# A change to a kernel

A Trainium2 kernel in Tile for eight cores. Each change is traced through the code before it is run; then its result is given, and at the end why.

## The inputs

From the reference program:

~~~python
kernel_name = 'mk_xattn_ffn_d1_seqx_r2_6991c6'
~~~

The reference program's inputs, by name, type and shape, before any split over the cores:

~~~text
x: bfloat16 [4, 1024, 512]
ctx_1024: bfloat16 [4, 1024, 512]
L0_xattn_Wq: bfloat16 [512, 512]
L0_xattn_bq: bfloat16 [512]
L0_xattn_Wk: bfloat16 [512, 512]
L0_xattn_bk: bfloat16 [512]
L0_xattn_Wv: bfloat16 [512, 512]
L0_xattn_bv: bfloat16 [512]
L0_xattn_Wo: bfloat16 [512, 512]
L0_xattn_bo: bfloat16 [512]
L0_ffn_clip_x: bfloat16 [1]
L0_ffn_clip_down: bfloat16 [1]
L0_ffn_w_gate: bfloat16 [1408, 512]
L0_ffn_w_up: bfloat16 [1408, 512]
L0_ffn_w_down: bfloat16 [512, 1408]
~~~

## The kernel

This version passes the check below.

~~~python
import ml_dtypes
import numpy as np
import concourse.bass as bass
import concourse.tile as tile
from concourse import mybir
from concourse.libnrt import (
    PhysicalAddress,
    get_dma_mask_from_physical,
    logical_to_physical_core_id,
)
F32 = mybir.dt.float32
BF16 = mybir.dt.bfloat16
I8 = mybir.dt.int8
ALU = mybir.AluOpType
ACTF = mybir.ActivationFunctionType
AX = mybir.AxisListType
I32 = mybir.dt.int32
BIG = 1.0e25
ENG = mybir.EngineType
D = 512
H = 16
DH = 32
SCALE = DH ** -0.5
NI = 11
NPBF = ml_dtypes.bfloat16
def input_shard_spec():
    b = ("core_a", "core_b")
    e = ("core_a", "core_b", "hbm")
    return {
        "x": (b, None, None),
        "ctx_1024": (b, None, None),
        "L0_ffn_w_down": (e, None),
    }
def kernel(tc, ins, outs):
    nc = tc.nc
    out = outs[0]
    x, ctx = ins["x"], ins["ctx_1024"]
    group = [list(range(8))]
    def core_target(arm, rank):
        base = arm.logical - arm.logical % 8
        phys = logical_to_physical_core_id(base + rank, arm.node_id_4, trn_type="TRN2")
        pa = PhysicalAddress.from_phys(phys, node_id=arm.node_id_4)
        mask = get_dma_mask_from_physical(int(arm) % 128, phys)
        return pa, mask
    pid = nc.partition_id()
    par = pid % 2
    from contextlib import ExitStack
    with ExitStack() as es:
        sb = es.enter_context(tc.sbuf_pool(name="sb", bufs=1))
        dr = None
        def T(shape, dt, name, **kw):
            return sb.tile(shape, dt, name=name, **kw)
        kT_own = T([128, 4, 512], BF16, "kT_own")
        kT_par = T([128, 4, 512], BF16, "kT_par")
        v_own = T([128, 4, H, DH + 1], BF16, "v_own")
        v_par = T([128, 4, H, DH + 1], BF16, "v_par")
        wgu_all = T([128, 8, 3, 4, 128], BF16, "wgu_all")
        wd_all = T([128, 8, NI, 64], BF16, "wd_all")
        mx1_all = T([1, 8, 1], F32, "mx1_all")
        mx2_all = T([1, 8, 1], F32, "mx2_all")
        outg = [T([128, 8, 512], BF16, f"outg{t}") for t in range(4)]
        chunks = [(0, 0, 256), (0, 256, 512), (1, 0, 256), (1, 256, 512), (2, 0, 256), (2, 256, 512), (3, 0, 256), (3, 256, 512)]
        cc = es.enter_context(
            tc.collective(
                replica_groups=group,
                shared_outs=[kT_par[:], v_par[:], wgu_all[:], wd_all[:], mx1_all[:], mx2_all[:]]
                + [o[:] for o in outg],
                sems=7 + len(chunks),
            )
        )
        s_k0, s_k1, s_v, s_wgu, s_wd, s_m1, s_m2, *s_out = cc.sems
        c_in = T([128, 4, D], BF16, "c_in")
        x_in = T([128, 4, D], BF16, "x_in")
        cv = ctx[0].rearrange("(s p h) d -> h p s d", h=2, p=128)
        xv = x[0].rearrange("(s p h) d -> h p s d", h=2, p=128)
        wts = {}
        def load_w(n, eng):
            w = T([128, 4, D], BF16, n, tag=n)
            eng.dma_start(out=w[:], in_=ins["L0_xattn_" + n][:, :].rearrange("(k p) n -> p k n", p=128))
            wts[n] = w
        id_d = nc.inline_tensor(np.eye(128, dtype=np.float32).astype(NPBF), name="id_tab")
        warm = T([128, 512], BF16, "warm")
        nc.vector.memset(warm[:], 0.0)
        idf_d = nc.inline_tensor(np.eye(128, dtype=np.float32), name="idf_tab")
        ident = T([128, 128], BF16, "ident")
        bqT = T([128, 4], BF16, "bqT")
        bkT = T([128, 4], BF16, "bkT")
        bv_b = T([128, D], BF16, "bv_b")
        bo_b = T([128, D], BF16, "bo_b")
        wg_in = T([128, 3, D], BF16, "wg_in")
        wd_in = T([64, 128 * NI], BF16, "wd_in")
        clipv = T([128, 2], BF16, "clipv")
        mask = T([128, 2, 128], BF16, "mask")
        identf = T([128, 128], F32, "identf")
        wk = wts["Wk"] = T([128, 4, D], BF16, "Wk", tag="Wk")
        wk_src = ins["L0_xattn_Wk"][:, :].rearrange("(k p) n -> p k n", p=128)
        with tc.manual_schedule(engines={ENG.SP, ENG.Activation}):
            for arm in tc.SwitchCoreId([ENG.SP, ENG.Activation], n=512):
                hh = arm.logical % 2
                nc.scalar.dma_start(out=ident[:], in_=id_d[:, :])
                for q0 in (0, 2):
                    nc.sync.dma_start(out=c_in[:, q0 : q0 + 2], in_=cv[hh, :, q0 : q0 + 2])
                nc.scalar.dma_start(out=wk[:, :, 0:256], in_=wk_src[:, :, 0:256])
                for q0 in (0, 2):
                    nc.sync.dma_start(out=x_in[:, q0 : q0 + 2], in_=xv[hh, :, q0 : q0 + 2])
            nc.scalar.dma_start(out=wk[:, :, 256:512], in_=wk_src[:, :, 256:512])
            nc.sync.dma_start(out=bkT[:], in_=ins["L0_xattn_bk"][:].rearrange("(g p) -> p g", p=128))
            load_w("Wv", nc.sync)
            nc.sync.dma_start(out=bv_b[:], in_=ins["L0_xattn_bv"][:].unsqueeze(0).broadcast_to([128, D]))
            load_w("Wq", nc.sync)
            nc.sync.dma_start(out=bqT[:], in_=ins["L0_xattn_bq"][:].rearrange("(g p) -> p g", p=128))
        wo_in = wts["Wo"] = T([128, 4, D], BF16, "Wo", tag="Wo")
        def late_loads():
            nc.sync.dma_start(out=wd_in[:], in_=ins["L0_ffn_w_down"][:, :])
            for arm in tc.SwitchCoreId([ENG.SP], n=512):
                rk = arm.logical % 8
                r6 = rk % 6
                for m, n, r0 in ((0, "L0_ffn_w_gate", 128 * rk), (1, "L0_ffn_w_up", 128 * rk),
                                 (2, "L0_ffn_w_gate" if r6 < 3 else "L0_ffn_w_up", 1024 + 128 * (r6 % 3))):
                    nc.sync.dma_start(out=wg_in[:, m], in_=ins[n][r0 : r0 + 128, :])
            nc.sync.dma_start(out=wo_in[:], in_=ins["L0_xattn_Wo"][:, :].rearrange("(k p) n -> p k n", p=128))
            nc.sync.dma_start(out=bo_b[:], in_=ins["L0_xattn_bo"][:].unsqueeze(0).broadcast_to([128, D]))
            nc.sync.dma_start(out=clipv[:, 0:1], in_=ins["L0_ffn_clip_x"][:].unsqueeze(0).broadcast_to([128, 1]))
            nc.sync.dma_start(out=clipv[:, 1:2], in_=ins["L0_ffn_clip_down"][:].unsqueeze(0).broadcast_to([128, 1]))
            mk = np.zeros((2, 128, 2, 128), np.float32)
            for hh in range(2):
                for ti, kh in enumerate((hh, 1 - hh)):
                    kk = kh + 2 * np.arange(128)[:, None]
                    qq = hh + 2 * np.arange(128)[None, :]
                    mk[hh, :, ti, :] = (qq >= kk)
            mk_d = nc.inline_tensor(mk.reshape(2, 128, 256).astype(NPBF), name="mk_tab")
            nc.sync.dma_start(
                out=mask[:].rearrange("p t q -> p (t q)"),
                in_=mk_d[:, :, :][bass.ds(par, 1)].rearrange("o p q -> (o p) q"),
            )
            nc.sync.dma_start(out=identf[:], in_=idf_d[:, :])
        ones1 = T([1, 128], F32, "ones1")
        nc.vector.memset(ones1[:], 1.0)
        ones1b = T([1, 128], BF16, "ones1b")
        nc.vector.memset(ones1b[:], 1.0)
        onesp = T([128, 1], F32, "onesp")
        nc.vector.memset(onesp[:], 1.0)
        mhalf = T([128, 4], F32, "mhalf")
        nc.vector.memset(mhalf[:], -0.5)
        psA = ExitStack()
        psS = psA.enter_context(tc.psum_pool(name="psS", bufs=2))
        psN = psA.enter_context(tc.psum_pool(name="psN", bufs=2))
        psP = psA.enter_context(tc.psum_pool(name="psP", bufs=2))
        qp = es.enter_context(tc.sbuf_pool(name="qp", bufs=2))
        frA = ExitStack()
        pb = frA.enter_context(tc.sbuf_pool(name="pb", bufs=8))
        def pp(shape, dt):
            return psP.tile(shape, dt, name="pp", tag="pp")
        nacc = [0]
        def pa(shape, dt):
            nacc[0] += 1
            return pp(shape, dt) if nacc[0] % 2 else psN.tile(shape, dt, name="acc", tag="acc")
        def transp(src_blocks, dst, evac, alloc=None):
            pt = (alloc or pp)([128, 4, 128], BF16)
            for k, s in enumerate(src_blocks):
                nc.tensor.transpose(pt[:, k, :], s, ident[:])
            evac(dst, pt[:])
        def ev_dve(dst, src):
            nc.vector.tensor_copy(out=dst, in_=src)
        def ev_act(dst, src):
            nc.scalar.copy(out=dst, in_=src)
        def partner_send(dst, src, sem):
            for arm in tc.SwitchCoreId([ENG.Pool], n=512):
                r = arm.logical % 8
                pa, msk = core_target(arm, r ^ 1)
                cc.remote_dma(dst, src, remote_sem=sem, pid=pa.pnc, routing_id=pa.rid, dma_engine_mask=msk)
        def ln_rs(mv, rs, t0, nt, pfx):
            ve = T([128, 4], F32, pfx + f"_ve{t0}")
            nc.vector.tensor_scalar(out=ve[:, t0 : t0 + nt], in0=mv[:, t0 : t0 + nt, 1], scalar1=1e-5, scalar2=None, op0=ALU.add)
            nc.gpsimd.tensor_tensor(out=rs[:, t0 : t0 + nt], in0=ve[:, t0 : t0 + nt], in1=mhalf[:, t0 : t0 + nt], op=ALU.pow)
        cT = T([128, 4, 512], BF16, "cT")
        mv1 = T([128, 4, 2], F32, "mv1")
        rs1 = T([128, 4], F32, "rs1")
        st1 = T([128, 4, 6], F32, "st1")
        xn = T([128, 4, D], BF16, "xn")
        xnT = T([128, 4, 512], BF16, "xnT")
        qbd = T([128, 4, H, 128], BF16, "qbd")
        xres = T([128, 4, D], F32, "xres")
        bkf = T([128, 4], F32, "bkf")
        bqf = T([128, 4], F32, "bqf")
        sig = T([128, 2], F32, "sig")
        kTs = (kT_own, kT_par)
        vs = (v_own, v_par)
        rd_all = T([128, 4, H], F32, "rd_all")
        x1 = xres
        st2 = T([128, 4, 6], F32, "st2")
        mv2 = T([128, 4, 2], F32, "mv2")
        rs2 = T([128, 4], F32, "rs2")
        xn2 = T([128, 4, D], BF16, "xn2", tag="Wv")
        xnT2 = T([128, 4, 512], BF16, "xnT2", tag="Wk")
        pm1 = T([128, 5], F32, "pm1")
        def k_proj(m):
            pk = pp([128, 512], F32) if m >= 2 else psS.tile([128, 512], F32, name="sc", tag="sc")
            for k in range(4):
                nc.tensor.matmul(pk[:], lhsT=wts["Wk"][:, k, 128 * m : 128 * m + 128], rhs=cT[:, k, :],
                                 start=(k == 0), stop=(k == 3))
            nc.scalar.activation(out=kT_own[:, m, :], in_=pk[:], func=ACTF.Identity, bias=bkf[:, m : m + 1])
        def k_send(m, sem):
            partner_send(kT_par[:, m : m + 2], kT_own[:, m : m + 2], sem)
            cc.wait_inc(sem, 16, acquire=[kT_par[:, m : m + 2]])
        def q_proj(m):
            pq = pp([128, 512], F32)
            for k in range(4):
                nc.tensor.matmul(pq[:], lhsT=wts["Wq"][:, k, 128 * m : 128 * m + 128], rhs=xnT[:, k, :],
                                 start=(k == 0), stop=(k == 3))
            qT = qp.tile([128, 4, 128], BF16, name="qT", tag="qT")
            nc.scalar.activation(out=qT[:], in_=pq[:].rearrange("p (t q) -> p t q", q=128), func=ACTF.Identity,
                                 bias=bqf[:, m : m + 1])
            for j in range(4):
                r = slice(32 * j, 32 * j + 32)
                nc.vector.tensor_copy(out=qbd[r, :, 4 * m + j, :], in_=qT[r])
        def v_proj(t, alloc=None):
            pv_ = (alloc or pp)([128, 512], F32)
            for k in range(4):
                nc.tensor.matmul(pv_[:], lhsT=cT[:, k, 128 * t : 128 * t + 128], rhs=wts["Wv"][:, k, :],
                                 start=(k == 0), stop=(k == 3))
            nc.vector.tensor_tensor(out=v_own[:, t, :, 0:DH], in0=pv_[:].rearrange("p (h d) -> p h d", d=DH),
                                    in1=bv_b[:].rearrange("p (h d) -> p h d", d=DH), op=ALU.add)
        def v_send():
            partner_send(v_par[:], v_own[:], s_v)
            cc.wait_inc(s_v, 16, acquire=[v_par[:]])
        units = []
        for hf in range(2):
            units += [(s, g, s) for s in range(3) for g in (2 * hf, 2 * hf + 1)]
        units += [(3, g, s) for g in range(4) for s in (3, 0, 1, 2)]
        NU = len(units)
        Ps, accs, a_t = {}, {}, {}
        def scores(i):
            qt, g, seg = units[i]
            sc = psS.tile([128, 2, 4, 128], F32, name="sc", tag="sc")
            for ti in range(2):
                nc.tensor.matmul(sc[:, ti], lhsT=kTs[ti][:, g, 128 * seg : 128 * seg + 128], rhs=qbd[:, qt, 4 * g : 4 * g + 4, :],
                                 start=True, stop=True)
            P = pb.tile([128, 2, 4, 128], BF16, name="P", tag="P")
            nc.scalar.activation(out=P[:], in_=sc[:], func=ACTF.Exp, scale=SCALE)
            if qt == 3 and seg == 3:
                nc.gpsimd.tensor_tensor(out=P[:], in0=P[:], in1=mask[:].unsqueeze(2).broadcast_to([128, 2, 4, 128]), op=ALU.mult)
            Ps[i] = P
        pv_order = list(range(12))
        for b in range(12, NU, 4):
            pv_order += [b + 1, b, b + 2, b + 3]
        def norm(qt, h0, h1):
            rd = rd_all[:, qt, h0:h1]
            o = accs[0][:, h0 % 8 : h0 % 8 + h1 - h0]
            nc.vector.reciprocal(out=rd, in_=o[:, :, DH])
            nc.vector.tensor_tensor(out=a_t[qt][:, 32 * h0 : 32 * h1].rearrange("p (h d) -> p h d", d=DH),
                                    in0=o[:, :, 0:DH], in1=rd.unsqueeze(2).broadcast_to([128, h1 - h0, DH]), op=ALU.mult)
        def pv(n):
            i = pv_order[n]
            P = Ps.pop(i)
            qt, g, seg = units[i]
            first = qt < 3 or n % 4 == 0
            last = qt < 3 or n % 4 == 3
            if g % 2 == 0 and first:
                accs[0] = psN.tile([128, 8, DH + 1], F32, name="acc", tag="acc")
            acc = accs[0]
            for j in range(4):
                for ti in range(2):
                    nc.tensor.matmul(acc[:, 4 * (g % 2) + j, :], lhsT=P[:, ti, j, :], rhs=vs[ti][:, seg, 4 * g + j, :],
                                     start=(g % 2 == 0 and first and j == 0 and ti == 0), stop=(last and ti == 1),
                                     skip_group_check=True)
            if last and g == 1:
                a_t[qt] = pb.tile([128, 512], BF16, name="a_t", tag="a_t", bufs=4)
            if last and qt == 3 and g >= 2:
                norm(3, 4 * g, 4 * g + 4)
            elif last and g % 2 == 1:
                norm(qt, 4 * g - 4, 4 * g + 4)
        aTs, po_ = {}, {}
        def o_a(t, k0=0, k1=4, on_act=False):
            if k0 == 0:
                aTs[t] = pb.tile([128, 4, 128], BF16, name="aT", tag="aT", bufs=4)
            pt = pp([128, 4, 128], BF16)
            for k in range(k0, k1):
                nc.tensor.transpose(pt[:, k, :], a_t[t][:, 128 * k : 128 * k + 128], ident[:])
            (ev_act if on_act else ev_dve)(aTs[t][:, k0:k1], pt[:, k0:k1])
        def o_mm(t, g0, g1, first):
            for g in range(g0, g1):
                nc.tensor.matmul(po_[t][:], lhsT=aTs[t][:, g, :], rhs=wts["Wo"][:, g, :], start=(first and g == 0), stop=(g == 3))
        def o_stats(t, src):
            nc.vector.bn_stats(out=st2[:, t, :], in_=src)
            nc.vector.bn_aggr(out=mv2[:, t, :], in_=st2[:, t, :])
            ln_rs(mv2, rs2, t, 1, "ln2")
        def o_b(t):
            po_[t] = pp([128, 512], F32)
            o_mm(t, 0, 4, True)
            nc.vector.tensor_tensor(out=x1[:, t, :], in0=po_[t][:], in1=xres[:, t, :], op=ALU.add)
            o_stats(t, x1[:, t, :])
        def o_c(t):
            nc.vector.tensor_scalar(out=xn2[:, t, :], in0=x1[:, t, :], scalar1=mv2[:, t, 0:1], scalar2=rs2[:, t : t + 1],
                                    op0=ALU.subtract, op1=ALU.mult)
        def o_m(t):
            nc.vector.tensor_reduce(out=pm1[:, t : t + 1], in_=xn2[:, t, :], axis=AX.X, op=ALU.max, apply_absolute_value=True)
        def psc(shape, dt):
            return psS.tile(shape, dt, name="sc", tag="sc")
        def o_d(t, alloc=None, ev=ev_dve):
            transp([xn2[:, t, 128 * k : 128 * k + 128] for k in range(4)], xnT2[:, :, 128 * t : 128 * t + 128], ev, alloc)
        mxw = T([128, 3], F32, "mxw")
        scw = T([128, 3], F32, "scw")
        inw = T([128, 3], F32, "inw")
        w8 = T([128, 3, D], I8, "w8")
        wq = T([128, 3, D], BF16, "wq")
        own_gu = T([128, 3, 4, 128], BF16, "wgu_own")
        mxd = T([64, 1], F32, "mxd")
        scd = T([64, 1], F32, "scd")
        ind = T([64, 1], F32, "ind")
        wd8 = T([64, 128 * NI], I8, "wd8")
        wdq = T([64, 128 * NI], BF16, "wdq")
        own_d = T([128, NI, 64], BF16, "wd_own")
        def gu_max(m):
            nc.vector.tensor_reduce(out=mxw[:, m : m + 1], in_=wg_in[:, m], axis=AX.X, op=ALU.max, apply_absolute_value=True)
        def gu_scale():
            nc.vector.tensor_scalar(out=scw[:], in0=mxw[:], scalar1=1.0 / 127.0, scalar2=None, op0=ALU.mult)
            nc.vector.reciprocal(out=inw[:], in_=scw[:])
        def gu_quant(m):
            nc.vector.tensor_scalar(out=w8[:, m], in0=wg_in[:, m], scalar1=inw[:, m : m + 1], scalar2=None, op0=ALU.mult)
            nc.vector.tensor_scalar(out=wq[:, m], in0=w8[:, m], scalar1=scw[:, m : m + 1], scalar2=None, op0=ALU.mult)
        def gu_tr(m):
            transp([wq[:, m, 128 * k : 128 * k + 128] for k in range(4)], own_gu[:, m], ev_dve)
        def gu_send():
            inc = cc.remote_dma_broadcast_einops(
                wgu_all[:].rearrange("p r m k c -> p r (m k c)"), own_gu[:].rearrange("p m k c -> p (m k c)"),
                remote_sem=s_wgu, repeat="R p c -> S p R c")
            cc.wait_inc(s_wgu, inc, acquire=[wgu_all[:]])
        def d_max():
            nc.vector.tensor_reduce(out=mxd[:], in_=wd_in[:], axis=AX.X, op=ALU.max, apply_absolute_value=True)
            nc.vector.tensor_scalar(out=scd[:], in0=mxd[:], scalar1=1.0 / 127.0, scalar2=None, op0=ALU.mult)
            nc.vector.reciprocal(out=ind[:], in_=scd[:])
        def d_q8():
            nc.vector.tensor_scalar(out=wd8[:], in0=wd_in[:], scalar1=ind[:], scalar2=None, op0=ALU.mult)
        def d_q():
            nc.vector.tensor_scalar(out=wdq[:], in0=wd8[:], scalar1=scd[:], scalar2=None, op0=ALU.mult)
        def d_tr():
            for t0, n in ((0, 8), (8, 3)):
                pt = pp([128, 8, 64], BF16)
                for i in range(n):
                    t = t0 + i
                    nc.tensor.transpose(pt[:, i, :], wdq[:, 128 * t : 128 * t + 128], ident[0:64, 0:64])
                nc.vector.tensor_copy(out=own_d[:, t0 : t0 + n, :], in_=pt[:, 0:n, :])
        def d_send():
            inc = cc.remote_dma_broadcast_einops(
                wd_all[:].rearrange("p r t c -> p r (t c)"), own_d[:].rearrange("p t c -> p (t c)"),
                remote_sem=s_wd, repeat="R p c -> S p R c")
            cc.wait_inc(s_wd, inc, acquire=[wd_all[:]])
        sg1 = T([1, 2, 128], F32, "sg1")
        def clip_scales():
            nc.scalar.activation(out=sig[:], in_=clipv[:], func=ACTF.Exp, scale=-1.0)
            nc.vector.tensor_scalar(out=sig[:], in0=sig[:], scalar1=1.0, scalar2=None, op0=ALU.add)
            nc.vector.reciprocal(out=sig[:], in_=sig[:])
            nc.vector.tensor_scalar(out=sig[:], in0=sig[:], scalar1=1.0 / 127.0, scalar2=None, op0=ALU.mult)
            for m in range(2):
                nc.gpsimd.tensor_copy(out=sg1[:, m], in_=sig[0:1, m : m + 1].broadcast_to([1, 128]))
        def warm_pe(n):
            pw = pp([128, 512], F32)
            for _ in range(n):
                nc.tensor.matmul(pw[:], lhsT=warm[:, 0:128], rhs=warm[:], start=True, stop=True)
        def warm_s(n):
            pw = psN.tile([128, 512], F32, name="acc", tag="acc")
            for _ in range(n):
                nc.tensor.matmul(pw[:], lhsT=warm[:, 0:128], rhs=warm[:], start=True, stop=True)
        gmin = T([128, 1], F32, "gmin")
        gsum = T([128, 1], F32, "gsum")
        gok = T([128, 1], F32, "gok")
        unsafe = T([1, 1], I32, "unsafe")
        def guard_flags():
            flat = rd_all[:].rearrange("p t h -> p (t h)")
            nc.vector.tensor_reduce(out=gmin[:], in_=flat, axis=AX.X, op=ALU.min)
            nc.vector.tensor_reduce(out=gsum[:], in_=flat, axis=AX.X, op=ALU.add)
            nc.vector.tensor_scalar(out=gok[:], in0=gmin[:], scalar1=1.0 / BIG, scalar2=None, op0=ALU.is_gt)
            nc.vector.scalar_tensor_tensor(out=gok[:], in0=gsum[:], scalar=BIG, in1=gok[:], op0=ALU.is_lt, op1=ALU.mult)
        def guard_count():
            pc = pp([1, 1], F32)
            nc.tensor.matmul(pc[:], lhsT=onesp[:], rhs=gok[:], start=True, stop=True)
            pcs.append(pc)
        pcs = []
        def guard_test():
            pc = pcs[0]
            nc.vector.tensor_scalar(out=unsafe[:], in0=pc[:], scalar1=127.5, scalar2=None, op0=ALU.is_lt)
        def redo_attention():
            mT = pb.tile([128, 2, 128], F32, name="mT", tag="mT", bufs=1)
            pt = pp([128, 2, 128], BF16)
            for ti in range(2):
                nc.tensor.transpose(pt[:, ti, :], mask[:, ti, :], ident[:])
            nc.vector.tensor_scalar(out=mT[:], in0=pt[:], scalar1=1.0, scalar2=1.0e30, op0=ALU.subtract, op1=ALU.mult)
            a_f = pb.tile([128, 4, 512], BF16, name="a_f", tag="a_f", bufs=1)
            with tc.For_i(0, H, 1) as h:
                for qt in range(4):
                    segs = (0, 1, 2, 3) if qt == 3 else (qt,)
                    n = len(segs)
                    ps = psS.tile([128, 4, 2, 128], F32, name="sc", tag="sc")
                    for si, seg in enumerate(segs):
                        for ti in range(2):
                            nc.tensor.matmul(
                                ps[:, si, ti, :],
                                lhsT=qbd[:, qt, bass.ds(h, 1), :].rearrange("p o q -> p (o q)"),
                                rhs=kTs[ti][:, bass.ds(h // 4, 1), 128 * seg : 128 * seg + 128].rearrange("p o q -> p (o q)"),
                                start=True, stop=True)
                    if qt == 3:
                        nc.vector.tensor_tensor(out=ps[:, 3], in0=ps[:, 3], in1=mT[:], op=ALU.add)
                    sm = pb.tile([128, 4], F32, name="sm", tag="sm", bufs=2)
                    nc.vector.tensor_reduce(out=sm[:, 0:1], in_=ps[:, 0:n], axis=AX.XYZ, op=ALU.max)
                    nc.vector.tensor_scalar(out=sm[:, 1:2], in0=sm[:, 0:1], scalar1=-SCALE, scalar2=None, op0=ALU.mult)
                    Pq = pb.tile([128, 4, 2, 128], BF16, name="P", tag="P")
                    nc.scalar.activation(out=Pq[:, 0:n], in_=ps[:, 0:n], func=ACTF.Exp, bias=sm[:, 1:2], scale=SCALE,
                                         accum_out=sm[:, 2:3])
                    nc.vector.reciprocal(out=sm[:, 3:4], in_=sm[:, 2:3])
                    pT = pp([128, 4, 2, 128], BF16)
                    for si in range(n):
                        for ti in range(2):
                            nc.tensor.transpose(pT[:, si, ti, :], Pq[:, si, ti, :], ident[:])
                    PT = pb.tile([128, 4, 2, 128], BF16, name="P", tag="P")
                    nc.vector.tensor_copy(out=PT[:, 0:n], in_=pT[:, 0:n])
                    acc = psN.tile([128, DH], F32, name="acc", tag="acc")
                    for si, seg in enumerate(segs):
                        for ti in range(2):
                            nc.tensor.matmul(acc[:], lhsT=PT[:, si, ti, :],
                                             rhs=vs[ti][:, seg, bass.ds(h, 1), 0:DH].rearrange("p o d -> p (o d)"),
                                             start=(si == 0 and ti == 0), stop=(si == n - 1 and ti == 1))
                    nc.vector.tensor_scalar(out=a_f[:, qt, bass.ds(h * DH, DH)], in0=acc[:], scalar1=sm[:, 3:4], scalar2=None,
                                            op0=ALU.mult)
            with tc.For_i(0, 4, 1) as qv:
                def at(ap):
                    return ap[:, bass.ds(qv, 1)].rearrange("p o d -> p (o d)")
                aT = pb.tile([128, 4, 128], BF16, name="aT", tag="aT", bufs=4)
                transp([a_f[:, bass.ds(qv, 1), 128 * k : 128 * k + 128].rearrange("p o d -> p (o d)") for k in range(4)],
                       aT[:], ev_act)
                po = pp([128, 512], F32)
                nc.tensor.matmul(po[:], lhsT=ident[:], rhs=at(x_in), start=True, stop=False)
                nc.tensor.matmul(po[:], lhsT=ones1b[:], rhs=bo_b[0:1, :], start=False, stop=False)
                for g in range(4):
                    nc.tensor.matmul(po[:], lhsT=aT[:, g, :], rhs=wts["Wo"][:, g, :], start=False, stop=(g == 3))
                nc.scalar.copy(out=at(x1), in_=po[:])
                st = pb.tile([128, 12], F32, name="st", tag="st", bufs=1)
                nc.vector.bn_stats(out=st[:, 0:6], in_=po[:])
                nc.vector.bn_aggr(out=st[:, 6:8], in_=st[:, 0:6])
                nc.vector.tensor_scalar(out=st[:, 8:9], in0=st[:, 7:8], scalar1=1e-5, scalar2=None, op0=ALU.add)
                nc.gpsimd.tensor_tensor(out=st[:, 9:10], in0=st[:, 8:9], in1=mhalf[:, 0:1], op=ALU.pow)
                nc.vector.tensor_scalar(out=at(xn2), in0=po[:], scalar1=st[:, 6:7], scalar2=st[:, 9:10],
                                        op0=ALU.subtract, op1=ALU.mult)
                nc.vector.tensor_reduce(out=pm1[:, bass.ds(qv, 1)], in_=at(xn2), axis=AX.X, op=ALU.max,
                                        apply_absolute_value=True)
                transp([xn2[:, bass.ds(qv, 1), 128 * k : 128 * k + 128].rearrange("p o d -> p (o d)") for k in range(4)],
                       xnT2[:, :, bass.ds(qv * 128, 128)], ev_act)
        with tc.manual_schedule(engines={ENG.PE, ENG.Activation, ENG.DVE, ENG.Pool}):
            warm_pe(7)
            nc.gpsimd.memset(qbd[:, :, 0:4, :], 0.0)
            nc.gpsimd.memset(qbd[:, :, 4:8, :], 0.0)
            nc.gpsimd.memset(v_own[:, :, :, DH : DH + 1], 1.0)
            nc.gpsimd.tensor_copy(out=bkf[:], in_=bkT[:])
            def x_norm(t):
                nc.vector.tensor_scalar(out=xn[:, t, :], in0=x_in[:, t, :], scalar1=mv1[:, t, 0:1], scalar2=rs1[:, t : t + 1],
                                        op0=ALU.subtract, op1=ALU.mult)
            def x_tr(t, ev):
                transp([xn[:, t, 128 * k : 128 * k + 128] for k in range(4)], xnT[:, :, 128 * t : 128 * t + 128], ev, pa)
            def x_stats(t0):
                for t in range(t0, t0 + 2):
                    nc.vector.bn_stats(out=st1[:, t, :], in_=x_in[:, t, :])
                for t in range(t0, t0 + 2):
                    nc.vector.bn_aggr(out=mv1[:, t, :], in_=st1[:, t, :])
                ln_rs(mv1, rs1, t0, 2, "ln1")
            def x_res(t):
                nc.gpsimd.tensor_tensor(out=xres[:, t, :], in0=x_in[:, t, :], in1=bo_b[:], op=ALU.add)
            for t in range(4):
                transp([c_in[:, t, 128 * k : 128 * k + 128] for k in range(4)], cT[:, :, 128 * t : 128 * t + 128],
                       ev_dve if t % 2 else ev_act, pa)
            x_stats(0)
            k_proj(0)
            k_proj(1)
            k_send(0, s_k0)
            x_stats(2)
            for w in (wd_in[0:1, 0:1], wg_in[0:1, 0, 0:1], wo_in[0:1, 0, 0:1], bo_b[0:1, 0:1]):
                nc.gpsimd.memset(w, 0.0)
            late_loads()
            nc.gpsimd.tensor_copy(out=bqf[:], in_=bqT[:])
            nc.gpsimd.memset(qbd[:, :, 8:12, :], 0.0)
            for t in range(4):
                x_norm(t)
            k_proj(2)
            k_proj(3)
            k_send(2, s_k1)
            nc.gpsimd.memset(qbd[:, :, 12:16, :], 0.0)
            v_proj(0, pa)
            for t in range(4):
                x_tr(t, ev_dve if t % 2 else ev_act)
            v_proj(1, pa)
            q_proj(0)
            q_proj(1)
            v_proj(2)
            for t in range(3):
                x_res(t)
            def o_res(g):
                if g == 0:
                    po_[3] = pp([128, 512], F32)
                o_mm(3, g, g + 1, True)
            after = {
                0: [lambda: v_proj(3), v_send, lambda: gu_max(0), lambda: gu_max(1)],
                1: [lambda: q_proj(2), lambda: gu_max(2), gu_scale],
                2: [lambda: q_proj(3)],
                4: [lambda: gu_quant(0)],
                5: [lambda: gu_quant(1)],
                6: [lambda: gu_tr(0), lambda: gu_quant(2)],
                7: [lambda: gu_tr(1)],
                8: [lambda: gu_tr(2), gu_send],
                9: [d_max],
                10: [clip_scales],
                11: [d_q8],
                12: [lambda: o_a(0, on_act=True)],
                13: [d_q],
                14: [lambda: o_b(0), lambda: o_a(1, on_act=True)],
                15: [d_tr, d_send],
                16: [lambda: o_c(0)],
                17: [lambda: o_b(1), lambda: o_a(2, on_act=True)],
                18: [lambda: o_m(0)],
                19: [lambda: o_c(1)],
                20: [lambda: o_b(2)],
                21: [lambda: o_m(1)],
                22: [lambda: o_c(2)],
                23: [lambda: o_m(2)],
                24: [lambda: o_a(3, 0, 2)],
                26: [lambda: o_res(0)],
                27: [lambda: o_a(3, 2, 3), lambda: o_res(1)],
            }
            npv = 0
            for i in range(NU):
                scores(i)
                top = 0 if i < 4 else min(i - 2, npv + 2)
                while npv < top:
                    pv(npv)
                    npv += 1
                for f in after.get(i, []):
                    f()
            while npv < NU:
                pv(npv)
                npv += 1
            po = po_[3]
            loc3 = T([128, 1], F32, "loc3")
            nc.tensor.matmul(po[:], lhsT=ident[:], rhs=x_in[:, 3, :], start=False, stop=False)
            o_res(2)
            o_a(3, 3, 4)
            guard_flags()
            nc.vector.tensor_reduce(out=loc3[:], in_=pm1[:, 0:3], axis=AX.X, op=ALU.max)
            nc.tensor.matmul(po[:], lhsT=ones1b[:], rhs=bo_b[0:1, :], start=False, stop=False)
            o_mm(3, 3, 4, False)
            guard_count()
            o_d(0, psc, ev_act)
            o_d(1, psc, ev_act)
            warm_s(2)
            o_d(2, psc, ev_act)
            o_stats(3, po[:])
            dx = T([128, 512], F32, "dx", tag="cT")
            dmax = T([128, 1], F32, "dmax")
            loc = T([128, 1], F32, "m1_loc")
            nc.vector.tensor_scalar(out=dx[:], in0=po[:], scalar1=mv2[:, 3, 0:1], scalar2=None, op0=ALU.subtract)
            guard_test()
            nc.vector.tensor_reduce(out=dmax[:], in_=dx[:], axis=AX.X, op=ALU.max, apply_absolute_value=True)
            nc.scalar.copy(out=x1[:, 3, :], in_=po[:])
            nc.vector.tensor_scalar(out=loc[:], in0=dmax[:], scalar1=rs2[:, 3:4], scalar2=loc3[:], op0=ALU.mult, op1=ALU.max)
            snd1 = T([1, 1], F32, "snd1")
            def part_max(loc, snd, mk_ps):
                pt = mk_ps([1, 128], F32)
                nc.tensor.transpose(pt[:], loc[:], identf[:])
                nc.vector.tensor_reduce(out=snd[:], in_=pt[:], axis=AX.X, op=ALU.max)
            warm_s(4)
            part_max(loc, snd1, pp)
            warm_s(2)
            nc.vector.tensor_scalar(out=xn2[:, 3, :], in0=dx[:], scalar1=rs2[:, 3:4], scalar2=None, op0=ALU.mult)
            bad = nc.values_load(unsafe[0:1, 0:1], min_val=0, max_val=1)
            with tc.If(bad > 0):
                redo_attention()
                nc.vector.tensor_reduce(out=loc[:], in_=pm1[:, 0:4], axis=AX.X, op=ALU.max)
                redo = T([1, 1], F32, "redo")
                part_max(loc, redo, pp)
                nc.gpsimd.tensor_copy(out=snd1[:], in_=redo[:])
            o_d(3, psc)
            def exchange(snd, allbuf, sem, pfx, mk_ps, sg1, fill):
                inc = cc.remote_dma_broadcast_einops(allbuf[:], snd[:], remote_sem=sem, repeat="R p c -> S p R c")
                cc.wait_inc(sem, inc, acquire=[allbuf[:]])
                fill()
                pb_ = mk_ps([128, 8], F32)
                nc.tensor.matmul(pb_[:], lhsT=sg1, rhs=allbuf[:].rearrange("p r c -> p (r c)"), start=True, stop=True)
                gm = T([128, 1], F32, pfx + "_gm")
                nc.vector.tensor_reduce(out=gm[:], in_=pb_[:], axis=AX.X, op=ALU.max)
                return gm
            scr = T([128, 1], F32, "scr")
            nc.scalar.activation(out=scr[:], in_=mhalf[:, 0:1], func=ACTF.Silu)
            s1 = exchange(snd1, mx1_all, s_m1, "m1", pp, sg1[:, 0], lambda: None)
            warm_s(4)
            i1 = T([128, 1], F32, "i1")
            nc.vector.reciprocal(out=i1[:], in_=s1[:])
            xq8 = T([128, 4, 512], I8, "xq8")
            xqT = T([128, 4, 512], BF16, "xqT", tag="Wq")
            for k in (1, 3):
                nc.scalar.activation(out=xq8[:, k], in_=xnT2[:, k], func=ACTF.Copy, scale=i1[:])
            for k in (0, 1, 2, 3):
                if k % 2 == 0:
                    nc.vector.tensor_scalar(out=xq8[:, k], in0=xnT2[:, k], scalar1=i1[:], scalar2=None, op0=ALU.mult)
                nc.vector.tensor_copy(out=xqT[:, k], in_=xq8[:, k])
        psA.close()
        frA.close()
        psB = es.enter_context(tc.psum_pool(name="psB", bufs=1))
        gp = es.enter_context(tc.sbuf_pool(name="gp", bufs=3))
        hT = gp.tile([128, NI, 512], BF16, name="hT", bufs=1)
        pm2 = T([128, NI + 1], F32, "pm2")
        nb = 0
        def bank(shape, name):
            nonlocal nb
            nb += 1
            return psB.tile(shape, F32, name=f"{name}{nb}", tag=f"b{(nb - 1) % 7}")
        def mxbank(shape, dt):
            return psB.tile(shape, dt, name="mx", tag="mx")
        def wtile(m, k, t):
            if t < 8:
                return wgu_all[:, t, m, k, :]
            return wgu_all[:, t - 8 + 3 * m, 2, k, :]
        def ffn_act(t, pg, pu, c0, c1):
            sg = gp.tile([128, 512], F32, name="sg", tag="sg")
            nc.scalar.activation(out=sg[:, c0:c1], in_=pg[:, c0:c1], func=ACTF.Silu, scale=s1[:])
            nc.vector.tensor_tensor(out=hT[:, t, c0:c1], in0=pu[:, c0:c1], in1=sg[:, c0:c1], op=ALU.mult)
            c = t + (1 if c0 else 0)
            nc.vector.tensor_reduce(out=pm2[:, c : c + 1], in_=hT[:, t, c0:c1], axis=AX.X, op=ALU.max, apply_absolute_value=True)
        with tc.manual_schedule(engines={ENG.PE, ENG.Activation, ENG.DVE}):
            for ts in ((0, 1),) + tuple((t,) for t in range(2, NI)):
                banks = {(t, m): bank([128, 512], "pgu") for t in ts for m in range(2)}
                if len(ts) > 1:
                    order = [(k, t, m) for k in range(4) for t in ts for m in range(2)]
                else:
                    order = [(k, t, m) for t in ts for m in range(2) for k in range(4)]
                for c0, c1 in ((0, 256), (256, 512)) if ts[0] == NI - 1 else ((0, 512),):
                    if c0:
                        banks = {(t, m): bank([128, 512], "pgu") for t in ts for m in range(2)}
                    for k, t, m in order:
                        nc.tensor.matmul(banks[t, m][:, c0:c1], lhsT=wtile(m, k, t), rhs=xqT[:, k, c0:c1], start=(k == 0),
                                         stop=(k == 3))
                    for t in ts:
                        ffn_act(t, banks[t, 0], banks[t, 1], c0, c1)
            def warm_b(n):
                pw = bank([128, 512], "pw")
                for _ in range(n):
                    nc.tensor.matmul(pw[:], lhsT=warm[:, 0:128], rhs=warm[:], start=True, stop=True)
            loc2 = T([128, 1], F32, "loc2")
            snd2 = T([1, 1], F32, "snd2")
            warm_b(4)
            nc.vector.tensor_reduce(out=loc2[:], in_=pm2[:], axis=AX.X, op=ALU.max)
            part_max(loc2, snd2, mxbank)
            u2 = exchange(snd2, mx2_all, s_m2, "m2", mxbank, sg1[:, 1], lambda: warm_b(3))
            warm_b(4)
            s2 = T([128, 1], F32, "s2")
            i2 = T([128, 1], F32, "i2")
            nc.vector.reciprocal(out=i2[:], in_=u2[:])
        h8s, ots = {}, [o[:, 0] for o in outg]
        def quant(q, a, b, on_act):
            qs = slice(128 * q, 128 * q + 128)
            if on_act:
                nc.scalar.activation(out=h8s[q][:, a:b], in_=hT[:, a:b, qs], func=ACTF.Copy, scale=i2[:])
            else:
                nc.vector.tensor_scalar(out=h8s[q][:, a:b], in0=hT[:, a:b, qs], scalar1=i2[:], scalar2=None, op0=ALU.mult)
        def widen(q, a, b):
            qs = slice(128 * q, 128 * q + 128)
            nc.vector.tensor_copy(out=hT[:, a:b, qs], in_=h8s[q][:, a:b])
        with tc.manual_schedule(engines={ENG.PE, ENG.Activation, ENG.DVE}):
            for q in range(4):
                h8s[q] = gp.tile([128, NI, 128], I8, name="h8", tag="h8", bufs=4)
            quant(0, 4, 8, True)
            quant(0, 8, NI, True)
            for q in range(1, 4):
                quant(q, 0, NI, True)
            quant(0, 0, 4, False)
            nc.vector.tensor_tensor(out=s2[:], in0=u2[:], in1=s1[:], op=ALU.mult)
            for a, b in ((0, 4), (4, 8), (8, 10), (10, NI), ):
                widen(0, a, b)
            for ci, (q, n0, n1) in enumerate(chunks):
                pd = bank([128, 512], "pd")
                for t in range(NI):
                    nc.tensor.matmul(pd[:, 0 : n1 - n0], lhsT=hT[:, t, 128 * q : 128 * q + 128], rhs=wd_all[:, n0 // 64 : n1 // 64, t, :],
                                     start=(t == 0), stop=(t == NI - 1))
                nc.vector.scalar_tensor_tensor(out=ots[q][:, n0:n1], in0=pd[:, 0 : n1 - n0], scalar=s2[:], in1=x1[:, q, n0:n1],
                                               op0=ALU.mult, op1=ALU.add)
                if q < 3 and n0 == 0:
                    widen(q + 1, 0, 8)
                    widen(q + 1, 8, 10)
                    widen(q + 1, 10, NI)
        ov = out[:, :, :].rearrange("b (s p h) d -> s p b h d", h=2, p=128)
        for arm in tc.SwitchCoreId([ENG.Pool, ENG.SP], n=512):
            r = arm.logical % 8
            if r:
                pa, msk = core_target(arm, 0)
            for ci, (q, n0, n1) in enumerate(chunks):
                if r == 0:
                    b0 = 1 if ci < 2 else 0
                    if ci == 0:
                        for q_, a, b in chunks[:2]:
                            nc.sync.dma_start(out=ov[q_][:, 0, 0, a:b], in_=ots[q_][:, a:b])
                    cc.wait_inc(s_out[ci], 80, acquire=[outg[q][:, 1:8, n0:n1]])
                    if n1 - n0 == 512:
                        nc.sync.dma_start(out=ov[q][:, b0:4].rearrange("p b h d -> p b (h d)"),
                                          in_=outg[q][:, 2 * b0 : 8].rearrange("p (b h) d -> p b (h d)", h=2))
                    else:
                        for h2, bs in ((1, 0), (0, b0)):
                            nc.sync.dma_start(out=ov[q][:, bs:4, h2, n0:n1],
                                              in_=outg[q][:, :, n0:n1].rearrange("p (b h) d -> p b h d", h=2)[:, bs:4, h2])
                else:
                    cc.remote_dma(outg[q][:, r, n0:n1], ots[q][:, n0:n1], remote_sem=s_out[ci], pid=pa.pnc, routing_id=pa.rid,
                                  dma_engine_mask=msk)
~~~

## The check

Each version is built for the chip and then run in the instruction-level simulator with its race detector on. The run must end, and the outputs must be finite and agree with the reference within bounds. A version can fail by a data race, a semaphore race, a deadlock, NaN or inf, wrong values, a read of memory that it has not written, or a refusal by the build. The simulator fills memory that was never written with NaN and refuses most reads of bytes that still belong to an earlier tile. Tile gives a tile its slot at its first write; tiles of one tag take their slots in the order in which the code first writes them, while other ready work may be reordered; a deadlock over slots is found when the kernel is built.

## Change 1, to the kernel above

~~~diff
--- before.py
+++ after.py
@@ -234,8 +234,10 @@
             qt, g, seg = units[i]
             sc = psS.tile([128, 2, 4, 128], F32, name="sc", tag="sc")
             for ti in range(2):
-                nc.tensor.matmul(sc[:, ti], lhsT=kTs[ti][:, g, 128 * seg : 128 * seg + 128], rhs=qbd[:, qt, 4 * g : 4 * g + 4, :],
-                                 start=True, stop=True)
+                for j in range(4):
+                    r = slice(32 * j, 32 * j + 32)
+                    nc.tensor.matmul(sc[:, ti, j, :], lhsT=kTs[ti][r, g, 128 * seg : 128 * seg + 128], rhs=qbd[r, qt, 4 * g + j, :],
+                                     start=True, stop=True, tile_position=(32 * j, 0), skip_group_check=True)
             P = pb.tile([128, 2, 4, 128], BF16, name="P", tag="P")
             nc.scalar.activation(out=P[:], in_=sc[:], func=ACTF.Exp, scale=SCALE)
             if qt == 3 and seg == 3:
~~~

### Trace

1. The diff has one hunk, inside `scores(i)`. It replaces each full-height matmul (K=128, N=512, output `sc[:, ti]`) with four matmuls, one per `j`. Each has K=32 on partitions `r = slice(32*j, 32*j+32)`, M=128, N=128, output `sc[:, ti, j, :]`, `tile_position=(32 * j, 0)` and `skip_group_check=True`. It touches `kTs`, `qbd` and the `psS` tag "sc" (2 buffers). No semaphore, pool or shape changes.

2. Do the values survive the smaller contraction? `q_proj` writes `qbd[r, :, 4 * m + j, :]` from `qT[r]`, and the `memset` calls on `qbd[:, :, 0:4, :]` through `12:16` zero everything else. Head 4g+j is nonzero only on rows 32j to 32j+31, so the dropped rows contributed zero products. At i=0 (qt 0, g 0, seg 0), j=2, rows 64-95 of `kT_own[:, 0, 0:128]` meet `qbd[64:96, 0, 2, :]`, which is head 2. The arithmetic is equivalent.

3. Are the operands written before they are read? The `memset` calls and `q_proj(0)`, `q_proj(1)` precede the loop; units 0 to 5 use g in (0, 1). `after[1]` and `after[2]` run `q_proj(2)` and `q_proj(3)`, ahead of unit 6 with g=2. `k_proj` fills `kT_own`, and `k_send` with `acquire` covers `kT_par`. The new reads are subsets of the old ones, so those producers cover them.

4. Are the positions legal? For j=0..3 the operand starts are 0, 32, 64 and 96, equal to the row in `tile_position`; the output starts at partition 0, matching column 0. M=128 uses all four column strips. Both inputs are bf16 in SBUF, and N=128 stays in one bank. Nothing in the lines gives a refusal.

5. Which banks are written? `sc` is 2*4*128*4 = 4096 bytes per partition, two banks. `ti`=0 is the first bank and `ti`=1 the second. Within a bank, j=0 writes columns 0-127, j=1 128-255, j=2 256-383 and j=3 384-511, each on all 128 partitions. Four matmuls therefore hit every quadrant of one bank.

6. Does `start=True` on each of the four destroy a neighbour? It clears written-bits for the whole bank but not data. Each slice is a single-matmul group that overwrites its own columns and is never accumulated on later. The earlier slices keep their numbers. The flag question closes on `start=True, stop=True` per disjoint slice.

7. Can those four writes overlap in time? Their row positions are 0, 32, 64 and 96, so they occupy different row groups. The Trainium skill (TensorE) says such row tiles run concurrently, starting about 4 ns apart, while each streams 128 columns, about 53 ns warm. At i=0, ti=0, the j=1 matmul starts with j=0 still streaming into the same bank. The old code had one full-height matmul per bank, so it had no such pair.

8. Does anything order them? The lines carry no wait between the j iterations, all on the PE queue. The Trainium skill (PSUM) says different row tiles may not access the same bank at the same time, that software must synchronise them, and that two such writes into one bank and quadrant raise `PSUM_COLLISION`. Disjoint columns give no protection. Tile gives two TensorE instructions queue order only, which is not enough across row tiles. In-order start and completion of matmuls do not keep their write streams apart either.

9. Does this recur? `units` has 12+16 = 28 entries, each with two banks of four row tiles. In the middle, i=14, and at the end, i=27, the same pattern holds. Between `ti`=0 j=3 and `ti`=1 j=0 the bank differs, so that pair is harmless; j=0 to j=1 is not.

10. Other places: `activation(... func=ACTF.Exp ...)` reads `sc` after all eight writes through Tile's dependency, so the reader is ordered. Slot rotation of "sc" keeps one allocation per `scores` call, so no new slot cycle arises.

11. Weighing: values, flags, alignment and producers hold. The fault is concurrent writes by four row tiles into one PSUM bank with nothing separating them, met first at `scores(0)` and on every unit. The forecast is a PSUM bank conflict reported as a race; the remaining doubt is whether the check models concurrency between row tiles.

Verdict before the run: it fails with a data race (chance of passing: 13 in 100).

### Result

The version failed with a data race.

~~~text
concourse.bass_interp.WorkerRaceCondition: Worker process crashed during simulation: 1 (exit code 1), 4 (exit code 1), 5 (exit code 1), 6 (exit code 1), 7 (exit code 1), 8 (exit code 1)
Worker 1 raised bass_rust.PsumBankConflict: PSUM bank conflict (core 0): PE WRITE(sc_6003) and the earlier PE WRITE(sc_6003) both use PSUM bank 0, partitions 0-31, and nothing orders them: the earlier instruction is PE instruction #152 and engine PE is only synchronized with PE instructions through #134. PSUM collision: two Tensor Engine matmuls from different row tiles (stationary operands at SBUF partitions 0 and 32, tiling mode 32x128) write the same PSUM bank quadrant (partitions 0-127 and 0-127) without ordering. The PE array runs different row tiles of one tiling mode concurrently; on tr [cut]
Prior Instruction I-6004 :  PE Matmult wait:S[DVE_88]>=26 out=[dt.float32@sc_6003_set:[[1024, 128], [1, 128]]] in=[dt.bfloat16@qbd_3248_set:[[8192, 32], [1, 128]], dt.bfloat16@kT_own_104_set:[[2048, 32], [1, 128]]] start_tensor_calc=True stop_tensor_calc=True tile_size=(32, 128) tile_position=(0, 0) ldweights=False  layer=timed_kernel
Current Instruction I-6005 :  PE Matmult wait:S[DVE_88]>=27 out=[dt.float32@sc_6003_set+128:[[1024, 128], [1, 128]]] in=[dt.bfloat16@qbd_3248_set+262272:[[8192, 32], [1, 128]], dt.bfloat16@kT_own_104_set+65536:[[2048, 32], [1, 128]]] start_tensor_calc=True stop_tensor_calc=True tile_size=(32, 128) tile_position=(32, 0) ldweights=False  layer=timed_kernel
Prior Instruction Traceback:
File "kernel.py", line 531, in kernel
scores(i)
File "kernel.py", line 239, in scores
nc.tensor.matmul(sc[:, ti, j, :], lhsT=kTs[ti][r, g, 128 * seg : 128 * seg + 128], rhs=qbd[r, qt, 4 * g + j, :],
~~~

## Trying a fix

Step 8 found this fault: PE writes I-6004 and I-6005 to `sc_6003`, at SBUF rows 0 and 32, share PSUM bank 0 with PE synchronised only through #134. A repair must give each `j` its own bank; four banks fit only with `psS` at one buffer.

~~~diff
--- before.py
+++ after.py
@@ -144,5 +144,5 @@
         nc.vector.memset(mhalf[:], -0.5)
         psA = ExitStack()
-        psS = psA.enter_context(tc.psum_pool(name="psS", bufs=2))
+        psS = psA.enter_context(tc.psum_pool(name="psS", bufs=1))
         psN = psA.enter_context(tc.psum_pool(name="psN", bufs=2))
         psP = psA.enter_context(tc.psum_pool(name="psP", bufs=2))
@@ -233,12 +233,12 @@
         def scores(i):
             qt, g, seg = units[i]
-            sc = psS.tile([128, 2, 4, 128], F32, name="sc", tag="sc")
+            sc = psS.tile([128, 4, 4, 128], F32, name="sc", tag="sc")
             for ti in range(2):
                 for j in range(4):
                     r = slice(32 * j, 32 * j + 32)
-                    nc.tensor.matmul(sc[:, ti, j, :], lhsT=kTs[ti][r, g, 128 * seg : 128 * seg + 128], rhs=qbd[r, qt, 4 * g + j, :],
+                    nc.tensor.matmul(sc[:, j, ti, :], lhsT=kTs[ti][r, g, 128 * seg : 128 * seg + 128], rhs=qbd[r, qt, 4 * g + j, :],
                                      start=True, stop=True, tile_position=(32 * j, 0), skip_group_check=True)
             P = pb.tile([128, 2, 4, 128], BF16, name="P", tag="P")
-            nc.scalar.activation(out=P[:], in_=sc[:], func=ACTF.Exp, scale=SCALE)
+            nc.scalar.activation(out=P[:], in_=sc[:, :, 0:2, :].rearrange("p j t q -> p t j q"), func=ACTF.Exp, scale=SCALE)
             if qt == 3 and seg == 3:
                 nc.gpsimd.tensor_tensor(out=P[:], in0=P[:], in1=mask[:].unsqueeze(2).broadcast_to([128, 2, 4, 128]), op=ALU.mult)
~~~

Row tile `j` now writes only bank `j` of `sc`; its two `ti` writes share one row tile, so queue order suffices. `psS` still takes four banks, eight in all. With one slot each `sc` user waits for the previous reader, which always precedes it in program order, so no cycle should arise. The `Exp` reads only written columns, permuted back to P's order. The remaining risk is its read across four banks, or a conflict between tiling modes that the first one hid. Chance of passing: 85 in 100.

The patched version passed the check.

The patch cures the fault: each `j` keeps its 32-row tile and gets a bank to itself. Correction: "must give each `j` its own bank" is too strong; one full-height matmul per bank, or a wait between the writes, would also serve. It gives up the second "sc" buffer, so `scores(i + 1)` cannot overlap the `Exp` of unit i, nor `k_proj(1)` the evacuation of `k_proj(0)`. The patched version was not run on a chip.

## Why change 1 failed

The Trainium skill (PSUM) gives the deciding rule: different row tiles must not write one bank quadrant unsynchronised. Before the change, one matmul over all 128 partitions wrote each bank of `sc`, so no second row tile existed there.

The fault is real on a chip: the same page reports error 1004 for such writes at four or more fp32 columns per matmul, and these have 128. This kernel was not run on one.

The trace in hindsight. Steps 7 and 8 decided it, and they hold. Step 9 holds too: its pair across `ti` is harmless because the bank differs, and 12+16 = 28 recounts correctly.

The result settles step 11's doubt: the checker does model concurrent row tiles. The failing run never reached an output, so it left the equivalence of step 2 open. The patched version keeps the 32-row contractions and passed, which bears that step out within the check's bounds, along with step 6's point that `start=True` spares neighbouring data.

To carry over. When a full-height matmul is split into row tiles of one tiling mode, check that different row tiles write different PSUM bank quadrants or are ordered by a wait or an explicit drain; disjoint columns and queue order do not separate them.
